# Software pipelining of the shared node-product stage (transpose, copy back, multiply, take) in the GNN kernel, with its semaphore offsets, and removal of two unused names

A Trainium2 kernel in raw Bass, reviewed for correctness before it was run.

## The reference

~~~python
import numpy as np
import jax
import jax.numpy as jnp
def _softmax(x, axis=-1):
    return jax.nn.softmax(x, axis=axis)
def _gelu(x):
    return jax.nn.gelu(x, approximate=True)
def _silu(x):
    return jax.nn.silu(x)
def _sigmoid(x):
    return jax.nn.sigmoid(x)
def _layernorm(x, axis=-1, eps=1e-05):
    m = jnp.mean(x, axis=axis, keepdims=True)
    v = jnp.var(x, axis=axis, keepdims=True)
    return (x - m) / jnp.sqrt(v + eps)
def _scatter_add(tgt, idx, src, axis=0):
    return tgt.at[idx].add(src)
def _segment_sum(src, seg, n):
    return jax.ops.segment_sum(src, seg, n)
kernel_name = 'mk_gnn_preln_d4_gnn_r8_b5bb7b'
def setup_inputs(seed: int=0):
    np.random.seed(seed)
    _w = jnp.asarray
    def _rec_inputs():
        import jax
        import jax.numpy as jnp
        _gk = jax.random.key(seed)
        x = -0.0001006 + 1 * jax.random.normal(jax.random.fold_in(_gk, 1), (12500, 48), jnp.float32)
        src = jax.random.randint(jax.random.fold_in(_gk, 2), (400000,), 0, 12500, jnp.int32)
        dst = jax.random.randint(jax.random.fold_in(_gk, 3), (400000,), 0, 12500, jnp.int32)
        _o = jnp.argsort(dst, stable=True)
        src = src[_o]
        dst = dst[_o]
        edge_attr_40 = jax.random.uniform(jax.random.fold_in(_gk, 13), (400000, 40), jnp.float32, 0.0, 1)
        edge_type_4 = jax.random.randint(jax.random.fold_in(_gk, 15), (400000,), 0, 4, jnp.int32)
        edge_weight = jax.random.uniform(jax.random.fold_in(_gk, 16), (400000,), jnp.float32, 0.0, 6.99999)
        node_type_119 = jax.random.randint(jax.random.fold_in(_gk, 17), (12500,), 0, 119, jnp.int32)
        node_vec = jax.random.uniform(jax.random.fold_in(_gk, 18), (12500,), jnp.float32, 0.0, 1.49999)
        return (x, src, dst, edge_attr_40, edge_type_4, edge_weight, node_type_119, node_vec)
    x, src, dst, edge_attr_40, edge_type_4, edge_weight, node_type_119, node_vec = _rec_inputs()
    def _L0_gnn_setup():
        import jax, jax.numpy as jnp
        import numpy as np
        N_NODES = 12500
        N_EDGES = 200000
        IN_FEAT = 48
        OUT_FEAT = 48
        key = jax.random.key(seed)
        k_h, k_src, k_dst, k_tw, k_tb, k_pw, k_pb = jax.random.split(key, 7)
        lim = 1.0 / np.sqrt(IN_FEAT)
        return {'h': jax.random.normal(k_h, (N_NODES, IN_FEAT), dtype=jnp.float32), 'theta_w': jax.random.uniform(k_tw, (OUT_FEAT, IN_FEAT), jnp.float32, -lim, lim), 'theta_b': jax.random.uniform(k_tb, (OUT_FEAT,), jnp.float32, -lim, lim), 'phi_w': jax.random.uniform(k_pw, (OUT_FEAT, IN_FEAT), jnp.float32, -lim, lim), 'phi_b': jax.random.uniform(k_pb, (OUT_FEAT,), jnp.float32, -lim, lim), 'src': jax.random.randint(k_src, (N_EDGES,), 0, N_NODES, dtype=jnp.int64), 'dst': jax.random.randint(k_dst, (N_EDGES,), 0, N_NODES, dtype=jnp.int64)}
    _L0_gnn_all = _L0_gnn_setup()
    _L0_gnn_in = {k: v for k, v in _L0_gnn_all.items() if k in ('theta_w', 'theta_b', 'phi_w', 'phi_b')}
    del _L0_gnn_all
    def _L1_gnn_setup():
        import jax, jax.numpy as jnp
        import numpy as np
        CUTOFF = 6.0
        LN_EPS = 1e-05
        key = jax.random.key(seed)
        ks = jax.random.split(key, 16)
        N, E, H, R, NEL, G = (6250, 100000, 48, 40, 119, 32)
        inp = {'h': jax.random.normal(ks[0], (N, H), jnp.float32), 'edge_index': jax.random.randint(ks[1], (2, E), 0, N, jnp.int64), 'edge_attr': jax.random.uniform(ks[2], (E, R), jnp.float32), 'distances': jax.random.uniform(ks[3], (E,), jnp.float32) * 7.0, 'atom_z': jax.random.randint(ks[4], (N,), 0, NEL, jnp.int64), 'node_mult': jax.random.uniform(ks[5], (N,), jnp.float32) + 0.5, 'batch': jnp.zeros((N,), jnp.int64), 'W1': jax.random.normal(ks[6], (H, R), jnp.float32) / np.sqrt(R), 'b1': jax.random.normal(ks[7], (H,), jnp.float32) * 0.01, 'W2': jax.random.normal(ks[8], (H, H), jnp.float32) / np.sqrt(H), 'b2': jax.random.normal(ks[9], (H,), jnp.float32) * 0.01, 'emb': jax.random.normal(ks[10], (NEL, G), jnp.float32) * 0.01, 'adaptW': jax.random.normal(ks[11], (G, G), jnp.float32) * 0.01, 'gamma': jnp.ones((H,), jnp.float32), 'beta': jnp.zeros((H,), jnp.float32)}
        return inp
    _L1_gnn_all = _L1_gnn_setup()
    _L1_gnn_in = {k: v for k, v in _L1_gnn_all.items() if k in ('W1', 'b1', 'W2', 'b2', 'emb', 'adaptW', 'gamma', 'beta')}
    del _L1_gnn_all
    def _L2_gnn_setup():
        import jax, jax.numpy as jnp
        import numpy as np
        N_NODES = 12500
        N_EDGES = 200000
        C_IN = 48
        C_OUT = 48
        key = jax.random.key(seed)
        k_x, k_e, k_w = jax.random.split(key, 3)
        x = jax.random.normal(k_x, (N_NODES, C_IN), dtype=jnp.float32)
        edge_index = jax.random.randint(k_e, (2, N_EDGES), 0, N_NODES, dtype=jnp.int64)
        W = jax.random.normal(k_w, (C_IN, C_OUT), dtype=jnp.float32) * (1.0 / np.sqrt(C_IN))
        b = jnp.zeros((C_OUT,), dtype=jnp.float32)
        return {'x': x, 'edge_index': edge_index, 'W': W, 'b': b}
    _L2_gnn_all = _L2_gnn_setup()
    _L2_gnn_in = {k: v for k, v in _L2_gnn_all.items() if k in ('W', 'b')}
    del _L2_gnn_all
    def _L3_gnn_setup():
        import jax, jax.numpy as jnp
        import numpy as np
        N_NODES = 12500
        N_EDGES = 200000
        D_IN = 48
        D_OUT = 48
        N_REL = 4
        key = jax.random.key(seed)
        k1, k2, k3, k4, k5, k6 = jax.random.split(key, 6)
        h = jax.random.normal(k1, (N_NODES, D_IN), dtype=jnp.float32)
        norm_vals = jax.random.uniform(k2, (N_EDGES,), dtype=jnp.float32)
        W = jax.random.normal(k3, (N_REL * D_IN, D_OUT), dtype=jnp.float32) * 0.05
        b = jax.random.normal(k4, (D_OUT,), dtype=jnp.float32) * 0.05
        edge_index = jax.random.randint(k5, (2, N_EDGES), 0, N_NODES, dtype=jnp.int64)
        edge_relation = jax.random.randint(k6, (N_EDGES,), 0, N_REL, dtype=jnp.int32)
        return {'h': h, 'norm_vals': norm_vals, 'W': W, 'b': b, 'edge_index': edge_index, 'edge_relation': edge_relation}
    _L3_gnn_all = _L3_gnn_setup()
    _L3_gnn_in = {k: v for k, v in _L3_gnn_all.items() if k in ('W', 'b')}
    del _L3_gnn_all
    return {'x': x, 'src': src, 'dst': dst, 'edge_attr_40': edge_attr_40, 'edge_type_4': edge_type_4, 'edge_weight': edge_weight, 'node_type_119': node_type_119, 'node_vec': node_vec, 'L0_gnn_theta_w': _L0_gnn_in['theta_w'], 'L0_gnn_theta_b': _L0_gnn_in['theta_b'], 'L0_gnn_phi_w': _L0_gnn_in['phi_w'], 'L0_gnn_phi_b': _L0_gnn_in['phi_b'], 'L1_gnn_W1': _L1_gnn_in['W1'], 'L1_gnn_b1': _L1_gnn_in['b1'], 'L1_gnn_W2': _L1_gnn_in['W2'], 'L1_gnn_b2': _L1_gnn_in['b2'], 'L1_gnn_emb': _L1_gnn_in['emb'], 'L1_gnn_adaptW': _L1_gnn_in['adaptW'], 'L1_gnn_gamma': _L1_gnn_in['gamma'], 'L1_gnn_beta': _L1_gnn_in['beta'], 'L2_gnn_W': _L2_gnn_in['W'], 'L2_gnn_b': _L2_gnn_in['b'], 'L3_gnn_W': _L3_gnn_in['W'], 'L3_gnn_b': _L3_gnn_in['b']}
def reference(x, src, dst, edge_attr_40, edge_type_4, edge_weight, node_type_119, node_vec, L0_gnn_theta_w, L0_gnn_theta_b, L0_gnn_phi_w, L0_gnn_phi_b, L1_gnn_W1, L1_gnn_b1, L1_gnn_W2, L1_gnn_b2, L1_gnn_emb, L1_gnn_adaptW, L1_gnn_gamma, L1_gnn_beta, L2_gnn_W, L2_gnn_b, L3_gnn_W, L3_gnn_b):
    import jax
    import jax.numpy as jnp
    def _L0_gnn_ref(h, theta_w, theta_b, phi_w, phi_b, src, dst):
        import jax, jax.numpy as jnp
        import numpy as np
        N_NODES = 12500
        N_EDGES = 200000
        IN_FEAT = 48
        OUT_FEAT = 48
        phi_all = h @ phi_w.T + phi_b
        diff = h[dst] - h[src]
        e = diff @ theta_w.T + theta_b + phi_all[src]
        out = jax.ops.segment_max(e, dst, num_segments=N_NODES)
        out = jnp.where(jnp.isneginf(out), 0.0, out)
        return out
    def _L1_gnn_ref(h, edge_index, edge_attr, distances, atom_z, node_mult, batch, W1, b1, W2, b2, emb, adaptW, gamma, beta):
        import jax, jax.numpy as jnp
        import numpy as np
        CUTOFF = 6.0
        LN_EPS = 1e-05
        src, dst = (edge_index[0], edge_index[1])
        N = h.shape[0]
        gate = jax.nn.silu(edge_attr @ W1.T + b1) @ W2.T + b2
        ei = emb[atom_z[src]]
        ej = emb[atom_z[dst]]
        adapt_logit = jnp.sum(ei * (ej @ adaptW.T), axis=-1, keepdims=True)
        gate = gate + adapt_logit
        cw = jnp.where(distances < CUTOFF, 0.5 * (jnp.cos(jnp.pi * distances / CUTOFF) + 1.0), 0.0)
        mj = node_mult[dst]
        msg = gate * h[dst] * (cw * mj)[:, None]
        agg = jax.ops.segment_sum(msg, src, num_segments=N)
        tot = jax.ops.segment_sum(mj, src, num_segments=N)
        agg = agg / jnp.clip(tot, 1e-08, None)[:, None]
        x = h + agg
        mu = jnp.mean(x, axis=-1, keepdims=True)
        var = jnp.mean(jnp.square(x - mu), axis=-1, keepdims=True)
        return (x - mu) / jnp.sqrt(var + LN_EPS) * gamma + beta
    def _L2_gnn_ref(x, edge_index, W, b):
        import jax, jax.numpy as jnp
        import numpy as np
        N_NODES = 12500
        N_EDGES = 200000
        C_IN = 48
        C_OUT = 48
        N = x.shape[0]
        loops = jnp.arange(N, dtype=edge_index.dtype)
        src = jnp.concatenate([edge_index[0], loops])
        dst = jnp.concatenate([edge_index[1], loops])
        deg = jax.ops.segment_sum(jnp.ones(src.shape, dtype=x.dtype), dst, num_segments=N)
        dinv = jnp.where(deg > 0, jax.lax.rsqrt(deg), 0.0)
        norm = dinv[src] * dinv[dst]
        h = x @ W
        msg = h[src] * norm[:, None]
        out = jax.ops.segment_sum(msg, dst, num_segments=N)
        return out + b
    def _L3_gnn_ref(h, norm_vals, W, b, edge_index, edge_relation):
        import jax, jax.numpy as jnp
        import numpy as np
        N_NODES = 12500
        N_EDGES = 200000
        D_IN = 48
        D_OUT = 48
        N_REL = 4
        n_nodes = h.shape[0]
        dst = edge_index[0]
        src = edge_index[1]
        hs = h[src]
        outs = []
        for r in range(N_REL):
            w = jnp.where(edge_relation == r, norm_vals, jnp.float32(0.0))
            msg = hs * w[:, None]
            outs.append(jax.ops.segment_sum(msg, dst, num_segments=n_nodes))
        hcat = jnp.concatenate(outs, axis=1)
        return hcat @ W + b
    edge_index = jnp.stack([src, dst])
    batch0 = jnp.zeros((12500,), jnp.int32)
    h = jnp.maximum(_layernorm(x, axis=-1), 0.0)
    x = x + _L0_gnn_ref(h, L0_gnn_theta_w, L0_gnn_theta_b, L0_gnn_phi_w, L0_gnn_phi_b, src, dst)
    h = jnp.maximum(_layernorm(x, axis=-1), 0.0)
    x = x + _L1_gnn_ref(h, edge_index, edge_attr_40, edge_weight, node_type_119, node_vec, batch0, L1_gnn_W1, L1_gnn_b1, L1_gnn_W2, L1_gnn_b2, L1_gnn_emb, L1_gnn_adaptW, L1_gnn_gamma, L1_gnn_beta)
    h = jnp.maximum(_layernorm(x, axis=-1), 0.0)
    x = x + _L2_gnn_ref(h, edge_index, L2_gnn_W, L2_gnn_b)
    h = jnp.maximum(_layernorm(x, axis=-1), 0.0)
    x = x + _L3_gnn_ref(h, edge_weight, L3_gnn_W, L3_gnn_b, edge_index, edge_type_4)
    return x
_drawn_inputs = setup_inputs
def setup_inputs(seed=0):
    import zlib
    import numpy as np
    out = dict(_drawn_inputs(seed))
    spreads = {'L1_gnn_gamma': (1.0, 0.2), 'L1_gnn_beta': (0.0, 0.1), 'L2_gnn_b': (0.0, 0.1)}
    factors = {'edge_attr_40': 8.0,
     'node_vec': 8.0,
     'L1_gnn_b1': 64.0,
     'L1_gnn_b2': 32.825,
     'L1_gnn_emb': 64.0,
     'L1_gnn_adaptW': 64.0,
     'L3_gnn_b': 8.0}
    for name, (base, spread) in spreads.items():
        noise = np.random.default_rng([zlib.crc32(name.encode()), seed]).standard_normal(out[name].shape)
        drawn = base * np.exp(spread * noise) if base else spread * noise
        out[name] = jnp.asarray(drawn.astype(out[name].dtype))
    for name, factor in factors.items():
        out[name] = (out[name] * factor).astype(out[name].dtype)
    return out
~~~

## The kernel before

This version passed the check below.

Parts that the change does not touch are left out, as marked.

~~~python
from contextlib import ExitStack
import concourse.bass as bass
from concourse import mybir
ALU = mybir.AluOpType
ACT = mybir.ActivationFunctionType
F32 = mybir.dt.float32
BF16 = mybir.dt.bfloat16
I32 = mybir.dt.int32
AX = mybir.AxisListType.X
P = 128
H = 48
A = 40
EM = 32
NZ = 119
NR = 4
N = 12500
E = 400000
NB = -(-N // P)
NP = NB * P
LAST = N - (NB - 1) * P
J = E // P
B = 24
NI = J // (2 * B)
TAIL = J - 2 * NI * B
T = 3328
BT = 26
NT = T // (2 * BT)
SR = 3250
XR = 3380
TP = T + 2 * BT
W0 = H + EM
WX = H + 1 + EM
WM = -(-3 * (H + 1) // 2)
WR = WM + 3
FMAX = 3.4028234663852886e38
EPS = 1e-5
PI = 3.141592653589793
JP = J + 2 * B
assert J * P == E and 2 * NI * B + TAIL == J and T >= J + 2 * NB and 2 * NT * BT == T
assert SR % (2 * NI) == XR % (2 * NI) == 0 and XR >= T and SR * P >= E + NP
class Steps:
    def __init__(self, eng, sem):
        self.eng, self.sem, self.n, self.base = eng, sem, 0, 0
    def __call__(self, ins):
        ins.then_inc(self.sem, 1)
        self.n += 1
        self.eng.wait_ge(self.sem, self.base + self.n)
    def wait_last(self, behind=0):
        self.n += 1
        self.eng.wait_ge(self.sem, self.base + (self.n - behind))
    def enter(self, i, per_turn):
        self.before, self.per_turn = self.n, per_turn
        self.base, self.n = i * per_turn + self.before, 0
    def leave(self, turns):
        assert self.n == self.per_turn, self.n
        self.base, self.n = 0, self.before + turns * self.per_turn
def bc(ap, dim, n):
    shape = list(ap.shape)
    shape[dim] = n
    return ap.to_broadcast(shape)
def nodes(dram):
    return dram.rearrange("(b p) c -> p b c", p=P)
class Shared:
    pass
def load_resident(nc, c, sem):
    d, r = c.d, c.r
    s_w, s_res, s_edge, s_edge_free, s_fill, s_iota, s_const, s_v, s_pe = (
        sem(n) for n in ("weight_loaded", "resident_loaded", "edge_loaded", "edge_cleared", "fill", "iota", "const", "load_dve", "load_pe"))
    with (
        nc.sbuf_tensor("iota_i", [P, P], I32) as iota_i,
        nc.sbuf_tensor("iota_p", [P, 1], I32) as iota_p,
        nc.sbuf_tensor("fall_scratch", [P, J], BF16) as scratch,
        nc.sbuf_tensor("falls", [P, 1], F32) as falls,
        nc.psum_tensor("falls_ps", [P, 512], F32) as falls_ps,
# ... lines 75 to 128 left out
def first_segments(nc, c, sem):
    r = c.r
    s_v, s_pe = sem("first_dve"), sem("first_pe")
    with (
        nc.sbuf_tensor("len_scratch", [P, J], BF16) as scratch,
        nc.sbuf_tensor("small", [P, 8], F32) as small,
        nc.sbuf_tensor("diag", [P, P], F32) as diag,
        nc.psum_tensor("full_ps", [P, 512], F32) as full_ps,
# ... lines 137 to 172 left out
    if relu:
        step(v.scalar_tensor_tensor(h, h, 0.0, rstd, ALU.max, ALU.mult))
    else:
        step(v.tensor_tensor(h, h, rstd, ALU.mult))
def root(nc, act, dve_ready, count, act_sem, stat):
    act.wait_ge(dve_ready, count)
    act.activation(stat[:, 2, :], stat[:, 1, :], ACT.Sqrt).then_inc(act_sem, 1)
class NodeProduct:
    CB = 4
    TURNS = (NB // CB) // 2
    def __init__(self, nc, ctx, sem, name, rhs, width):
        self.rhs, self.width = rhs, width
        self.place = ctx.enter_context(nc.sbuf_tensor(name + "_h", [P, 2, self.CB, H], F32))
        self.hT = ctx.enter_context(nc.sbuf_tensor(name + "_hT", [H, 2, self.CB * P], F32))
        self.tp = [ctx.enter_context(nc.psum_tensor(f"{name}_tp{s}", [H, self.CB * P], F32)) for s in range(2)]
        self.banks = 1 if width <= P else 2
        self.per = self.CB // self.banks
        self.out = [[ctx.enter_context(nc.psum_tensor(f"{name}_o{s}{k}", [P, self.per, 512 // self.per], F32))
                     for k in range(self.banks)] for s in range(2)]
        self.placed, self.turned, self.back, self.made, self.taken, self.pe_go = (
            sem(f"{name}_{n}") for n in ("placed", "turned", "back", "made", "taken", "pe_go"))
    def chunks(self, eng, body):
        with eng.Fori(0, self.TURNS) as i:
            for s in range(2):
                body(i * 2 + s, s, self.CB)
        body(2 * self.TURNS, 0, NB - 2 * self.CB * self.TURNS)
    def on_tensor(self, pe, ident):
        def chunk(g, s, nb):
            pe.wait_ge(self.placed, g + 1)
            pe.wait_ge(self.back, g + 1)
            pe.sem_inc(self.pe_go, 1)
            for b in range(nb):
                last = pe.transpose(self.tp[s][:, b * P:(b + 1) * P], self.place[:, s, b, :], ident[:, :])
            last.then_inc(self.turned, 1)
            pe.wait_ge(self.back, g + 3)
            for b in range(nb):
                k, o = divmod(b, self.per)
                last = pe.matmul(self.out[s][k][:, o, 0:self.width], lhsT=self.hT[:, s, b * P:(b + 1) * P], rhs=self.rhs,
                                 start=True, stop=True)
            last.then_inc(self.made, 1)
        self.chunks(pe, chunk)
    def on_scalar(self, act):
        act.sem_inc(self.back, 2)
        def chunk(g, s, nb):
            act.wait_ge(self.made, g + 1)
            act.wait_ge(self.turned, g + 1)
            act.activation(self.hT[:, s, 0:nb * P], self.tp[s][:, 0:nb * P], ACT.Copy).then_inc(self.back, 1)
        self.chunks(act, chunk)
    def on_vector(self, v, h, take):
        v.sem_inc(self.made, 2)
        def put(g, s, nb):
            v.tensor_scalar(self.place[:, s, 0:nb, :], h[:, bass.ds(g * self.CB, nb), :], 1.0, None, ALU.mult).then_inc(self.placed, 1)
        def get(g, s, nb):
            v.wait_ge(self.made, g + 3)
            rows = [self.out[s][k][:, 0:min(self.per, nb - k * self.per), 0:self.width] for k in range(-(-nb // self.per))]
            take(g, s, nb, rows).then_inc(self.taken, 1)
            v.wait_ge(self.taken, g + 1)
        with v.Fori(0, self.TURNS) as i:
            for s in range(2):
                put(i * 2 + s, s, self.CB)
            for s in range(2):
                get(i * 2 + s, s, self.CB)
        rest = NB - 2 * self.CB * self.TURNS
        put(2 * self.TURNS, 0, rest)
        get(2 * self.TURNS, 0, rest)
def layer0_tables(nc, c, sem):
    d, r = c.d, c.r
    NCH, CB = 7, 14
    CW = CB * P
    with ExitStack() as ctx:
        sb = lambda n, s, t=F32: ctx.enter_context(nc.sbuf_tensor(n, s, t))
        stat = sb("ln_stat", [P, 4, NB])
        wT = sb("w0T", [H, 2 * H])
        phiT = sb("phiT", [H, H])
        bias = sb("bias0", [P, 2, H])
        emb, embT, adT, embs = sb("emb", [NZ, EM]), sb("embT", [EM, NZ]), sb("adaptT", [EM, EM]), sb("embs", [NZ, 2 * EM])
        zrow, zhot = sb("zrow", [NZ, 2, CW], I32), sb("zhot", [NZ, 2, CW])
        rows = sb("rows0", [P, NB, W0])
        zps = [ctx.enter_context(nc.psum_tensor(f"zps{k}", [P, 7, 2 * EM], F32)) for k in range(2)]
        ld, zld, v_s, ready, rt, hs, ps, zh, zm, zt, wr = (
            sem(n) for n in ("l0_weights", "l0_types", "l0_dve", "l0_var", "l0_root", "l0_h", "l0_small_pe", "l0_hot", "l0_hot_mm",
                             "l0_hot_taken", "l0_rows_written"))
        np0 = NodeProduct(nc, ctx, sem, "n0", wT[:, :], 2 * H)
        block = ctx.enter_context(nc.Block())
        @block.sync
        def _(sp):
            sp.dma_start(wT[:, H:], d.theta_w.rearrange("o i -> i o")).then_inc(ld, 16)
            sp.dma_start(phiT[:, :], d.phi_w.rearrange("o i -> i o")).then_inc(ld, 16)
            sp.dma_start(embT[:, :], d.emb.rearrange("z k -> k z")).then_inc(ld, 16)
            sp.dma_start(adT[:, :], d.adaptW.rearrange("o i -> i o")).then_inc(ld, 16)
            sp.dma_start(emb[:, :], d.emb).then_inc(ld, 16)
            sp.dma_start(bias[:, 0, :], bcast_row(d.theta_b)).then_inc(ld, 16)
# ... lines 265 to 277 left out
        def _(v):
# ... lines 279 to 287 left out
            for k in range(NCH):
# ... lines 289 to 294 left out
                for q in range(2):
                    v.wait_ge(zm, 2 * k + q + 1)
                    b = k * CB + q * 7
                    step(v.tensor_copy(rows[:, b:b + 7, H:], zps[q][:, :, 0:EM]))
                    step(v.tensor_copy(r.e2[:, b:b + 7, :], zps[q][:, :, EM:]))
# ... lines 300 to 302 left out
            np0.on_vector(v, r.a, take)
            v.wait_ge(v_s, step.n + 2 * np0.TURNS + 1)
            v.sem_inc(wr, 1)
        @block.scalar
# ... lines 307 to 310 left out
        def _(pe):
# ... lines 312 to 314 left out
            for k in range(NCH):
                pe.wait_ge(zh, k + 1)
                for q in range(2):
                    if k >= 1:
                        pe.wait_ge(v_s, 11 + 4 * (k - 1) + 2 * (q + 1))
                    for b in range(7):
                        o = (q * 7 + b) * P
                        last = pe.matmul(zps[q][:, b, :], lhsT=zhot[:, k % 2, o:o + P], rhs=embs[:, :], start=True, stop=True)
                    last.then_inc(zm, 1)
            np0.on_tensor(pe, r.ident)
def bcast_row(ap, n=P):
    row = ap.rearrange("(o f) -> o f", o=1)
    return row.to_broadcast([n, row.shape[1]])
def sort_by_dst(nc, c, sem):
    d, r = c.d, c.r
    GB = 25
    GN = J // GB
    assert GB * GN == J
    F = 8
    with ExitStack() as ctx:
        sb = lambda n, s, t=F32: ctx.enter_context(nc.sbuf_tensor("so_" + n, s, t))
# ... lines 336 to 340 left out
        ps = ctx.enter_context(nc.psum_tensor("so_ps", [P, 2, 256], F32))
# ... lines 342 to 360 left out
        for digit in range(2):
            name = f"so{digit}_"
            dv, counted, based = sem(name + "dve"), sem(name + "counted"), sem(name + "based")
            with nc.Block() as block:
# ... lines 365 to 370 left out
                def _(v):
# ... lines 372 to 378 left out
                    step(v.memset(pos[:, :], 0.0))
                    with v.Fori(0, P) as b:
                        step.enter(b, 1)
                        step(v.tensor_scalar(mask[:, :], key[:, :], r.iota[:, bass.ds(b, 1)], 0.0, ALU.is_equal, ALU.add,
# ... lines 383 to 389 left out
                    step(v.scalar_tensor_tensor(here[:, :], start[:, :], -1.0, ps[:, 1, 0:P], ALU.add, ALU.add))
                    with v.Fori(0, P) as b:
                        step.enter(b, 4)
                        step(v.tensor_scalar(mask[:, :], key[:, :], r.iota[:, bass.ds(b, 1)], None, ALU.is_equal))
# ... lines 394 to 400 left out
            with nc.Block() as block:
                @block.vector
                def _(v):
                    step = Steps(v, dv2)
                    step(v.memset(rec[:, :, :], 0.0))
                    with v.Fori(0, GN) as i:
                        step.enter(i, 6)
                        cols, shifted = bass.ds(i * GB, GB), bass.ds(i * GB + 1, GB)
# ... lines 409 to 415 left out
                def _(gp):
                    with gp.Fori(0, GN) as i:
                        gp.wait_ge(ready, i + 1)
                        gp.sem_inc(go, 1)
# ... lines 420 to 465 left out
def gather_reduce(nc, c, sem, name, table, width, state_dram, largest):
    d, r = c.d, c.r
    first = largest
    HB = B // 2
    QB = 4
    TA = NI - NB // 2
    assert TA * 2 * QB >= NB and TA * 2 * QB <= P and NB % 2 == 0
    with ExitStack() as ctx:
        sb = lambda n, s, t=F32: ctx.enter_context(nc.sbuf_tensor(name + n, s, t))
# ... lines 475 to 479 left out
        if first:
# ... lines 481 to 488 left out
            cnt_ps = ctx.enter_context(nc.psum_tensor(name + "cnt_ps", [P, 512], F32))
            base_ps = ctx.enter_context(nc.psum_tensor(name + "base_ps", [P, 2, 256], F32))
# ... lines 491 to 494 left out
        def _(gp):
            def gather(s, nb):
                for b in range(nb):
                    gp.indirect_dma_start(ring[:, s, b, :], None, table,
                                          bass.IndirectOffsetOnAxis(ap=idx[:, s, b:b + 1], axis=0)).then_inc(gathered[s], 16)
            with gp.Fori(0, NI) as i:
                for s in range(2):
                    gp.wait_ge(idx_ready, i * 2 + (s + 1))
                    gp.sem_inc(pool_go, 1)
                    gather(s, B)
            gp.wait_ge(idx_ready, 2 * NI + 1)
            gather(0, TAIL)
        @block.sync
        def _(sp):
# ... lines 509 to 514 left out
            def store(g, s, nb):
# ... lines 516 to 519 left out
                sp.dma_start(state_v[:, bass.ds(g * B, nb), :], state[:, s, 0:nb, :]).then_inc(stored[s], 16)
            with sp.Fori(0, NI) as i:
                for s in range(2):
                    store(i * 2 + s, s, B)
            store(2 * NI, 0, TAIL)
            for s in range(2):
                sp.wait_ge(stored[s], 16 * (NI + 2 - s))
# ... lines 527 to 529 left out
        def _(v):
# ... lines 531 to 565 left out
            if first:
# ... lines 567 to 570 left out
                step(v.tensor_copy(key[:, :], keyi))
            def turn(i, extra):
                for s in range(2):
                    reduce(i, s, B)
# ... lines 575 to 579 left out
            if not first:
                with v.Fori(0, NI) as i:
                    step.enter(i, 2 * (B + 1))
                    turn(i, None)
                step.leave(NI)
                reduce(NI, 0, TAIL)
            else:
                def count_blocks(i, s):
# ... lines 588 to 591 left out
                def rank_block(i, s):
# ... lines 593 to 596 left out
                    step(v.tensor_tensor(r.pos, r.pos, scan[:, :], ALU.add))
                with v.Fori(0, TA) as i:
                    step.enter(i, 2 * (B + 4 + QB))
                    turn(i, count_blocks)
                step.leave(TA)
                v.sem_inc(counted, 1)
# ... lines 603 to 612 left out
                step(v.memset(r.pos, 0.0))
                with v.Fori(TA, NI) as i:
                    step.enter(i - TA, 2 * (B + 4 + 4))
                    turn(i, rank_block)
                step.leave(NI - TA)
                reduce(NI, 0, TAIL)
                v.wait_ge(pe_done, 1)
                step(v.tensor_copy(r.deg[:, :], cnt_ps[:, 0:NB]))
# ... lines 621 to 624 left out
        if first:
            @block.scalar
            def _(act):
# ... lines 628 to 631 left out
                act.wait_ge(zero_ready, 2)
                with act.Fori(0, NI) as i:
                    for s in range(2):
                        keep(i, s, B)
                        for array, rows, width in ((d.spread, SR, WX), (d.records, XR, WR)):
                            part = rows // (2 * NI) * width
                            act.dma_start(array.rearrange("(p j) c -> p (j c)", p=P)[:, bass.ds((i * 2 + s) * part, part)],
                                          zero[:, 0:part]).then_inc(zeroed, 16)
                keep(NI, 0, TAIL)
                act.wait_ge(zeroed, 64 * NI)
            @block.tensor
            def _(pe):
                pe.wait_ge(zero_ready, 2)
                pe.matmul(cnt_ps[:, 0:NB], lhsT=zb[:, :], rhs=zb[:, 0:NB], start=True, stop=False, skip_group_check=True)
                def columns(i, s, half, nb):
                    pe.wait_ge(hot_ready, i * 4 + (2 * s + half + 1))
                    for b in range(nb):
                        last = pe.matmul(cnt_ps[:, 0:NB], lhsT=hot[:, half, b, 0:P], rhs=hot[:, half, b, P:], start=False, stop=False,
                                         skip_group_check=True)
                    last.then_inc(hot_used, 1)
                def turns(lo, hi):
                    with pe.Fori(lo, hi) as i:
                        for s in range(2):
                            for half in range(2):
                                columns(i, s, half, HB)
                turns(0, TA)
                pe.wait_ge(counted, 1)
                pe.matmul(base_ps[:, 0, 0:P], lhsT=r.ones[:, :], rhs=cnt[:, :], start=True, stop=True)
                pe.matmul(base_ps[:, 1, 0:P], lhsT=r.before[:, :], rhs=cnt[:, :], start=True, stop=True).then_inc(base_made, 1)
                turns(TA, NI)
                columns(NI, 0, 0, TAIL)
                pe.matmul(cnt_ps[:, 0:NB], lhsT=zb[:, :], rhs=zb[:, 0:NB], start=False, stop=True, skip_group_check=True).then_inc(pe_done, 1)
def mend_and_take(nc, c, sem, name, state_dram, largest, ends, out):
    d, r = c.d, c.r
    with ExitStack() as ctx:
        sb = lambda n, s, t=F32: ctx.enter_context(nc.sbuf_tensor(name + n, s, t))
        last, lastT, flagT, carry, carried, row = (sb("last", [P, H]), sb("lastT", [H, P]), sb("flagT", [H, P]), sb("carry", [H, P + 1]),
                                                   sb("carried", [P, H]), sb("row", [P, H]))
        tps = ctx.enter_context(nc.psum_tensor(name + "t", [P, 512], F32))
        t2s = ctx.enter_context(nc.psum_tensor(name + "t2", [P, 512], F32))
        ld, rd, dv, pt, mended, taken, started, stored = (sem(f"{name}_{n}") for n in ("last", "row", "dve", "pe", "mended", "taken", "started", "stored"))
        block = ctx.enter_context(nc.Block())
        @block.sync
        def _(sp):
            sp.dma_start(last[:, :], state_dram[0:E, :].rearrange("(p j) c -> p j c", p=P)[:, J - 1, :]).then_inc(ld, 16)
            sp.wait_ge(ld, 16)
        @block.tensor
        def _(pe):
            pe.wait_ge(ld, 16)
            pe.transpose(tps[0:H, 0:P], last[:, :], r.ident[:, :]).then_inc(pt, 1)
            pe.wait_ge(started, 1)
            pe.transpose(t2s[:, 0:H], carry[:, 0:P], r.ident[0:H, 0:H]).then_inc(pt, 1)
        @block.vector
        def _(v):
            step = Steps(v, dv)
            if largest:
                step(v.tensor_scalar(flagT[:, :], r.full[:, :], 2.0, -1.0, ALU.mult, ALU.add))
                step(v.tensor_scalar(flagT[:, :], flagT[:, :], FMAX, None, ALU.mult))
            else:
                step(v.tensor_copy(flagT[:, :], r.full[:, :]))
            neutral = -FMAX if largest else 0.0
# ... lines 693 to 703 left out
        def _(gp):
# ... lines 705 to 708 left out
            for b in range(NB):
                gp.indirect_dma_start(out[:, b, :], None, state_dram, bass.IndirectOffsetOnAxis(ap=ends[:, b:b + 1], axis=0)).then_inc(taken, 16)
            gp.wait_ge(taken, 16 * NB)
def rows_of_dst(nc, c, sem):
    r = c.r
    with (
        nc.sbuf_tensor("rd_a", [P, 5, NB], F32) as w,
        nc.sbuf_tensor("rd_node", [P, NB], I32) as node,
        nc.psum_tensor("rd_ps", [P, 2, 256], F32) as ps,
# ... lines 718 to 741 left out
def layer0_finish(nc, c, sem):
    d, r = c.d, c.r
    with ExitStack() as ctx:
        took = ctx.enter_context(nc.sbuf_tensor("took0", [P, NB, H], F32))
        mend_and_take(nc, c, sem, "m0", d.state, True, r.ends, took)
        stat = ctx.enter_context(nc.sbuf_tensor("stat1", [P, 4, NB], F32))
        rows = ctx.enter_context(nc.sbuf_tensor("rows1", [P, NB, WX], F32))
# ... lines 749 to 796 left out
def layer1_edges(nc, c, sem):
    d, r = c.d, c.r
    SB = 8
    KB = B // SB
    with ExitStack() as ctx:
        sb = lambda n, s, t=F32: ctx.enter_context(nc.sbuf_tensor("e1" + n, s, t))
        spread, attr, emb = sb("spread", [P, 2, B, WX]), sb("attr", [P, 2, B, A]), sb("emb", [P, 2, B, EM])
        row = sb("row", [P, 2, B, WX])
        same = sb("same", [P, 2, B])
        prod, logit, coef, gate, lo = sb("prod", [P, B, EM]), sb("logit", [P, B]), sb("coef", [P, B]), sb("gate", [P, SB, H]), sb("lo", [P, B], I32)
        rec, slot = sb("rec", [P, 2, B, WR]), sb("slot", [P, 2, B], I32)
        message = sb("message", [P, B, H + 1])
# ... lines 809 to 811 left out
        ps = lambda n: [ctx.enter_context(nc.psum_tensor(f"e1{n}{s}", [P, 512], F32)) for s in range(2)]
        tp, hp, gp_ps = ps("tp"), ps("hp"), ps("gp")
        two = lambda n: [sem(f"e1_{n}{s}") for s in range(2)]
        spread_in, attr_in, emb_in, scattered = two("spread_in"), two("attr_in"), two("emb_in"), two("scattered")
        (w_in, cleared, first_row, spread_used, emb_used, turned, turned_back, hid, act_done, gated, gate_used, rec_ready, pool_go,
         dv, sp_go) = (sem("e1_" + n) for n in ("w_in", "cleared", "first_row", "spread_used", "emb_used", "turned", "turned_back",
                                              "hid", "act_done", "gated", "gate_used", "rec_ready", "pool_go", "dve", "sp_go"))
        block = ctx.enter_context(nc.Block())
        @block.sync
        def _(sp):
# ... lines 822 to 831 left out
            def load(g, s, nb):
                sp.wait_ge(turned, g * KB + 1)
                sp.sem_inc(sp_go, 1)
                with sp.If(unsorted > 0):
# ... lines 836 to 841 left out
                sp.dma_start(emb[:, s, 0:nb, :], emb_v[:, bass.ds(g * B, nb), :]).then_inc(emb_in[s], 16)
            with sp.Fori(0, NI) as i:
                for s in range(2):
                    load(i * 2 + s, s, B)
            load(2 * NI, 0, TAIL)
            for s in range(2):
                for q in (attr_in, spread_in, emb_in):
# ... lines 849 to 851 left out
        def _(pe):
# ... lines 853 to 857 left out
            def group(i, s, nb):
                pe.wait_ge(attr_in[s], i * 16 + 16)
                for k in range(-(-nb // SB)):
# ... lines 861 to 863 left out
                    for m in range(pairs):
                        b = k * SB + 2 * m
                        last = pe.transpose(tp[q][0:2 * A, m * P:(m + 1) * P], attr[:, s, b:b + 2, :].rearrange("p b a -> p (b a)"), r.ident[:, :])
                    last.then_inc(turned, 1)
                    pe.wait_ge(turned_back, u + 3)
                    pe.wait_ge(act_done, u + 1)
# ... lines 870 to 872 left out
                    for m in range(pairs):
                        last = pe.matmul(gp_ps[q][:, m * 2 * H:(m + 1) * 2 * H], lhsT=hidden[:, q, m * P:(m + 1) * P], rhs=w2[:, :],
                                         start=True, stop=True)
                    last.then_inc(gated, 1)
            with pe.Fori(0, NI) as i:
                for s in range(2):
# ... lines 879 to 881 left out
        def _(act):
# ... lines 883 to 885 left out
            def group(i, s, nb):
                for k in range(-(-nb // SB)):
                    u, q = i * (2 * KB) + (s * KB + k), (s * KB + k) % 2
                    n = min(SB // 2, -(-(nb - k * SB) // 2)) * P
                    act.wait_ge(hid, u + 1)
                    act.wait_ge(turned, u + KB + 2)
                    act.activation(attrT[:, q, 0:n], tp[q][0:2 * A, 0:n], ACT.Copy).then_inc(turned_back, 1)
                    act.wait_ge(gated, u + 1)
# ... lines 894 to 900 left out
        def _(gp):
# ... lines 902 to 911 left out
            scatter(0, TAIL)
            gp.wait_ge(scattered[0], 16 * (NI * B + TAIL))
            gp.wait_ge(scattered[1], 16 * NI * B)
        @block.vector
# ... lines 916 to 971 left out
def tile_blocks(nc, c, sem):
    r = c.r
    W = 512
    assert r.offset.shape[1] % W == 0
    with (
        nc.sbuf_tensor("tb_tile", [P, T // BT * 16], I32) as tile,
        nc.sbuf_tensor("tb_ge", [P, T // BT * 16], F32) as ge,
        nc.sbuf_tensor("tb_first", [P, P], F32) as first,
        nc.psum_tensor("tb_ft", [P, 512], F32) as ft,
        nc.psum_tensor("tb_n", [P, 2, 512], F32) as cnt,
        nc.Block() as block,
    ):
        it, pt, dv = sem("tb_iota"), sem("tb_pe"), sem("tb_dve")
        @block.gpsimd
        def _(gp):
            gp.iota(tile[:, :], pattern=[[BT, T // BT], [2, 16]], base=0, channel_multiplier=0).then_inc(it, 1)
        @block.tensor
        def _(pe):
# ... lines 990 to 1008 left out
def sum_by_src(nc, c, sem, name, table, accs, width):
# ... lines 1010 to 1012 left out
    RS = 4 if lay1 else 2
    TURNS = T // BT // RS
    HT = BT // 2
    assert TURNS * RS * BT == T
    with ExitStack() as ctx:
        sb = lambda n, s, t=F32: ctx.enter_context(nc.sbuf_tensor(name + n, s, t))
# ... lines 1019 to 1021 left out
        NPARTS = 3 if lay1 else 1
        banks = [[ctx.enter_context(nc.psum_tensor(f"{name}ps{s}{k}", [P, 512], F32)) for k in range(2)] for s in range(2)]
# ... lines 1024 to 1027 left out
        if not lay1:
            idx, small = sb("idx", [P, 2, BT], I32), sb("small", [P, 2, BT])
        block = ctx.enter_context(nc.Block())
        def sums(s, k):
            return banks[s][k // 10][:, k % 10 * width:(k % 10 + 1) * width]
        def groups(eng, body):
            with eng.Fori(0, TURNS) as i:
                for q in range(RS):
                    body(i, q, i * RS + q)
        if lay1:
            @block.sync
            def _(sp):
                rec_v = d.records.rearrange("(p j) c -> p j c", p=P)
                def load(i, q, g):
# ... lines 1042 to 1044 left out
                    sp.sem_inc(sp_go, 1)
                    sp.dma_start(ring[:, q, :, :], rec_v[:, bass.ds(g * BT, BT), :]).then_inc(landed[q], 16)
                groups(sp, load)
                load(TURNS, 0, TURNS * RS)
                for q in range(RS):
                    sp.wait_ge(landed[q], 16 * (TURNS + (q == 0)))
            @block.scalar
            def _(act):
                act.sem_inc(kept, 2 * RS)
                def finish(i, q, g):
                    act.wait_ge(landed[q], i * 16 + 16)
                    act.wait_ge(summed, i * (2 * RS) + (2 * q + 6))
                    for k in range(HT):
                        last = act.activation(hot[:, 2 * (q % 2) + 1, k, :], r.iota[:, :], ACT.Abs, bias=ring[:, q, HT + k, WM + 2:WM + 3], scale=-1.0)
                    last.then_inc(abs_done, 1)
                    cols = bass.ds(g * BT, BT)
                    act.activation(r.w3[:, cols], ring[:, q, :, WM], ACT.Copy)
                    act.activation(r.row3[:, cols], ring[:, q, :, WM + 1], ACT.Copy)
# ... lines 1063 to 1067 left out
        else:
            @block.gpsimd
            def _(gp):
                def gather(i, q, g):
                    gp.wait_ge(idx_ready, i * RS + (q + 1))
                    gp.sem_inc(go, 1)
                    for b in range(BT):
                        gp.indirect_dma_start(ring[:, q, b, :], None, table,
                                              bass.IndirectOffsetOnAxis(ap=idx[:, q, b:b + 1], axis=0)).then_inc(landed[q], 16)
                groups(gp, gather)
        @block.tensor
        def _(pe):
            pe.sem_inc(summed, 8)
            def products(i, q, g):
                pe.wait_ge(landed[q], (i + 1) * (16 if lay1 else 16 * BT))
                pe.wait_ge(free, g + 1)
                for half in range(2):
                    pe.wait_ge(hot_ready[half], g + 1)
                    for k in range(HT):
                        b = half * HT + k
                        for part in range(NPARTS):
                            last = pe.matmul(sums(q % 2, b // 2), lhsT=hot[:, 2 * (q % 2) + half, k, :],
                                             rhs=parts[:, q, b, part * width:(part + 1) * width],
                                             start=b % 2 == 0 and part == 0, stop=b % 2 == 1 and part == NPARTS - 1)
                    last.then_inc(summed, 1)
            groups(pe, products)
        @block.vector
        def _(v):
            step = Steps(v, dv)
            v.sem_inc(free, 2)
            def onehots(i, q, g):
                if lay1:
# ... lines 1100 to 1102 left out
                    return
                step(v.tensor_scalar(small[:, 0, :], r.lo3[:, bass.ds(g * BT, BT)], 1.0, None, ALU.mult))
                step(v.tensor_scalar(small[:, 1, :], r.w3[:, bass.ds(g * BT, BT)], 1.0, None, ALU.mult))
                for half in range(2):
                    for k in range(HT):
                        b = half * HT + k
                        last = v.tensor_scalar(hot[:, 2 * q + half, k, :], r.iota[:, :], small[:, 0, b:b + 1], small[:, 1, b:b + 1],
                                               ALU.is_equal, ALU.mult)
                    last.then_inc(hot_ready[half], 1)
                v.wait_ge(hot_ready[1], g + 1)
            def stage(g, s):
                v.tensor_scalar(idx[:, s, :], r.row3[:, bass.ds(g * BT, BT)], 0.0, None, ALU.add).then_inc(idx_ready, 1)
            for part in accs:
                step(v.memset(part[:, :, :], 0.0))
# ... lines 1117 to 1124 left out
            def add(i, q, g):
                onehots(i + (q + 1) // RS, (q + 1) % RS, g + 1)
                offs = load_offsets(nc, v, r.offset, g)
                v.wait_ge(summed, g * 2 + 10)
                for k in range(BT // 2):
                    part = flat[k % lanes][:, bass.ds(offs[k], width)]
                    v.tensor_tensor(part, part, sums(q % 2, k), ALU.add).then_inc(dv, 1)
                    step.wait_last(behind=0 if k == BT // 2 - 1 else lanes - 1)
                v.sem_inc(free, 1)
                if not lay1:
                    stage(g + 2, q)
            with v.Fori(0, TURNS) as i:
                step.enter(i, RS * (BT // 2 + (0 if lay1 else 2)))
                for q in range(RS):
                    add(i, q, i * RS + q)
            step.leave(TURNS)
def layer1_finish(nc, c, sem, acc):
    d, r = c.d, c.r
    with ExitStack() as ctx:
        sb = lambda n, s, t=F32: ctx.enter_context(nc.sbuf_tensor("f1" + n, s, t))
# ... lines 1145 to 1147 left out
        ld, dv, ready, rt, done, wr = (sem("f1_" + n) for n in ("w_in", "dve", "var", "root", "done", "written"))
        prod = NodeProduct(nc, ctx, sem, "n2", w[:, :], H)
        block = ctx.enter_context(nc.Block())
        @block.sync
# ... lines 1152 to 1160 left out
        def _(v):
# ... lines 1162 to 1177 left out
            def take(g, s, nb, rows):
                return v.tensor_tensor(r.a[:, bass.ds(g * prod.CB, nb), :], rows[0], bc(r.dinv[:, bass.ds(g * prod.CB, nb)].unsqueeze(2), 2, H), ALU.mult)
            prod.on_vector(v, r.a, take)
            v.sem_inc(done, 1)
        @block.scalar
        def _(act):
            for k in range(3):
                root(nc, act, ready, k + 1, rt, stat)
            prod.on_scalar(act)
        @block.tensor
        def _(pe):
            pe.wait_ge(ld, 48)
            prod.on_tensor(pe, r.ident)
def layer2_finish(nc, c, sem):
    d, r = c.d, c.r
    with ExitStack() as ctx:
        sb = lambda n, s, t=F32: ctx.enter_context(nc.sbuf_tensor("f2" + n, s, t))
        took = sb("took", [P, NB, H])
        mend_and_take(nc, c, sem, "m2", d.state2, False, r.ends, took)
        stat, b, w = sb("stat", [P, 4, NB]), sb("b", [P, 1, H]), sb("w", [H, NR * H])
        y = sb("y", [P, 2, NodeProduct.CB, NR * H])
        ld, dv, ready, rt = (sem("f2_" + n) for n in ("w_in", "dve", "var", "root"))
        wr = [sem(f"f2_written{s}") for s in range(2)]
        prod = NodeProduct(nc, ctx, sem, "n3", w[:, :], NR * H)
        block = ctx.enter_context(nc.Block())
        @block.sync
        def _(sp):
            sp.dma_start(w[:, :].rearrange("i (r o) -> i r o", r=NR), d.W_3.rearrange("(r i) o -> i r o", r=NR)).then_inc(ld, 16)
            sp.dma_start(b[:, 0, :], bcast_row(d.b_2)).then_inc(ld, 16)
            sp.wait_ge(ld, 32)
            rows_v = d.rows3.rearrange("(b p r) c -> p b (r c)", p=P, r=NR)
            for s in range(2):
                sp.sem_inc(wr[s], 16)
            def chunk(g, s, nb):
                sp.wait_ge(prod.taken, g + 1)
                sp.dma_start(rows_v[:, bass.ds(g * prod.CB, nb), :], y[:, s, 0:nb, :]).then_inc(wr[s], 16)
            prod.chunks(sp, chunk)
            sp.wait_ge(wr[0], 16 * (prod.TURNS + 2))
            sp.wait_ge(wr[1], 16 * (prod.TURNS + 1))
        @block.vector
        def _(v):
            step = Steps(v, dv)
            has = stat[:, 0, :]
            step(v.tensor_scalar(has, r.deg[:, :], 0.0, None, ALU.is_gt))
            step(v.tensor_tensor(took[:, :, :], took[:, :, :], bc(has.unsqueeze(2), 2, H), ALU.mult))
            step(v.tensor_tensor(r.a[:, :, :], r.a[:, :, :], took[:, :, :], ALU.add))
            step(v.tensor_tensor(r.a[:, :, :], r.a[:, :, :], bc(r.dinv[:, :].unsqueeze(2), 2, H), ALU.mult))
            v.wait_ge(ld, 32)
            step(v.tensor_tensor(r.a[:, :, :], r.a[:, :, :], bc(b[:, :, :], 1, NB), ALU.add))
            step(v.tensor_tensor(r.x[:, :, :], r.x[:, :, :], r.a[:, :, :], ALU.add))
            layernorm_relu(nc, v, step, (rt, 1), ready, r.a[:, :, :], r.x[:, :, :], took[:, :, :], stat)
            def take(g, s, nb, rows):
                v.wait_ge(wr[s], (g - s) * 8 + 16)
                for k, part in enumerate(rows):
                    n = part.shape[1]
                    last = v.tensor_copy(y[:, s, k * prod.per:k * prod.per + n, :], part)
                return last
            prod.on_vector(v, r.a, take)
        @block.scalar
        def _(act):
            root(nc, act, ready, 1, rt, stat)
            prod.on_scalar(act)
        @block.tensor
        def _(pe):
            pe.wait_ge(ld, 32)
            prod.on_tensor(pe, r.ident)
def layer3_finish(nc, c, sem, acc):
    d, r = c.d, c.r
    ld, dv = sem("f3_b_in"), sem("f3_dve")
    with nc.sbuf_tensor("f3b", [P, 1, H], F32) as b, nc.Block() as block:
# ... lines 1248 to 1257 left out
def gnn(nc, x, src, dst, edge_attr_40, edge_type_4, edge_weight, node_type_119, node_vec, theta_w, theta_b, phi_w, phi_b,
# ... lines 1259 to 1265 left out
    def dram(name, shape):
        return nc.dram_tensor(name, shape, F32, kind="Internal").ap()
# ... lines 1268 to 1278 left out
    with ExitStack() as ctx:
        ctx.enter_context(nc.allow_non_contiguous_dma("small loads, one value at a time"))
        used = []
        def sem(name):
            used.append(nc.alloc_semaphore(name=name))
# ... lines 1284 to 1288 left out
        def res(name, shape, t=F32):
            return ctx.enter_context(nc.sbuf_tensor("r_" + name, shape, t))
# ... lines 1291 to 1318 left out
        layer1_edges(nc, c, sem)
        r.offset = res("offset", [1, T // BT * 16], I32)
        tile_blocks(nc, c, sem)
        with nc.sbuf_tensor("acc1", [P, NB, H + 1], F32) as acc_even:
# ... lines 1323 to 1332 left out
        with nc.sbuf_tensor("acc3", [P, NB, H + 1], F32) as acc:
# ... lines 1334 to 1336 left out
_INS = ['x', 'src', 'dst', 'edge_attr_40', 'edge_type_4', 'edge_weight', 'node_type_119', 'node_vec', 'L0_gnn_theta_w',
        'L0_gnn_theta_b', 'L0_gnn_phi_w', 'L0_gnn_phi_b', 'L1_gnn_W1', 'L1_gnn_b1', 'L1_gnn_W2', 'L1_gnn_b2', 'L1_gnn_emb',
        'L1_gnn_adaptW', 'L1_gnn_gamma', 'L1_gnn_beta', 'L2_gnn_W', 'L2_gnn_b', 'L3_gnn_W', 'L3_gnn_b']
_OUTS = [((12500, 48), 'float32')]
def kernel(**inputs):
# ... lines 1342 to 1347 left out
    for name in _INS:
        a = _np.ascontiguousarray(inputs[name])
        arrays[f"in_{name}_dram"] = a
        args.append(nc.dram_tensor(f"in_{name}_dram", a.shape, _mybir.dt.from_np(a.dtype), kind="ExternalInput").ap())
    for i, (shape, dtype) in enumerate(_OUTS):
        dt = _mybir.dt.from_np(_np.dtype(dtype))
        args.append(nc.dram_tensor(f"out_{i}_dram", shape, dt, kind="ExternalOutput").ap())
# ... lines 1355 to 1359 left out
~~~

## The change

The node product puts four node blocks at a time into a staging tile, transposes them on the tensor engine, copies them back on the scalar engine, multiplies by the layer's weights and lets the vector engine take the result. The change overlaps these stages. The tensor engine transposes chunk g+1 before it multiplies chunk g, and the vector engine stages chunk g+2 before it takes chunk g. `taken` now starts at two credits, so that it also guards the product banks against being overwritten, and the one outside reader of that semaphore is moved by the same offset.

~~~diff
--- before.py
+++ after.py
@@ -23,9 +23,8 @@
 NI = J // (2 * B)
 TAIL = J - 2 * NI * B
 T = 3328
 BT = 26
-NT = T // (2 * BT)
 SR = 3250
 XR = 3380
 TP = T + 2 * BT
 W0 = H + EM
@@ -35,9 +34,9 @@
 FMAX = 3.4028234663852886e38
 EPS = 1e-5
 PI = 3.141592653589793
 JP = J + 2 * B
-assert J * P == E and 2 * NI * B + TAIL == J and T >= J + 2 * NB and 2 * NT * BT == T
+assert J * P == E and 2 * NI * B + TAIL == J and T >= J + 2 * NB
 assert SR % (2 * NI) == XR % (2 * NI) == 0 and XR >= T and SR * P >= E + NP
 class Steps:
     def __init__(self, eng, sem):
         self.eng, self.sem, self.n, self.base = eng, sem, 0, 0
@@ -196,22 +195,28 @@
             for s in range(2):
                 body(i * 2 + s, s, self.CB)
         body(2 * self.TURNS, 0, NB - 2 * self.CB * self.TURNS)
     def on_tensor(self, pe, ident):
-        def chunk(g, s, nb):
+        def turn(g, s, nb):
             pe.wait_ge(self.placed, g + 1)
-            pe.wait_ge(self.back, g + 1)
             pe.sem_inc(self.pe_go, 1)
             for b in range(nb):
                 last = pe.transpose(self.tp[s][:, b * P:(b + 1) * P], self.place[:, s, b, :], ident[:, :])
             last.then_inc(self.turned, 1)
+        def multiply(g, s, nb):
             pe.wait_ge(self.back, g + 3)
+            pe.wait_ge(self.taken, g + 1)
             for b in range(nb):
                 k, o = divmod(b, self.per)
                 last = pe.matmul(self.out[s][k][:, o, 0:self.width], lhsT=self.hT[:, s, b * P:(b + 1) * P], rhs=self.rhs,
                                  start=True, stop=True)
             last.then_inc(self.made, 1)
-        self.chunks(pe, chunk)
+        turn(0, 0, self.CB)
+        with pe.Fori(0, self.TURNS) as i:
+            for s in range(2):
+                turn(i * 2 + (s + 1), 1 - s, self.CB)
+                multiply(i * 2 + s, s, self.CB)
+        multiply(2 * self.TURNS, 0, NB - 2 * self.CB * self.TURNS)
     def on_scalar(self, act):
         act.sem_inc(self.back, 2)
         def chunk(g, s, nb):
             act.wait_ge(self.made, g + 1)
@@ -219,23 +224,30 @@
             act.activation(self.hT[:, s, 0:nb * P], self.tp[s][:, 0:nb * P], ACT.Copy).then_inc(self.back, 1)
         self.chunks(act, chunk)
     def on_vector(self, v, h, take):
         v.sem_inc(self.made, 2)
+        v.sem_inc(self.taken, 2)
         def put(g, s, nb):
             v.tensor_scalar(self.place[:, s, 0:nb, :], h[:, bass.ds(g * self.CB, nb), :], 1.0, None, ALU.mult).then_inc(self.placed, 1)
         def get(g, s, nb):
             v.wait_ge(self.made, g + 3)
             rows = [self.out[s][k][:, 0:min(self.per, nb - k * self.per), 0:self.width] for k in range(-(-nb // self.per))]
             take(g, s, nb, rows).then_inc(self.taken, 1)
-            v.wait_ge(self.taken, g + 1)
-        with v.Fori(0, self.TURNS) as i:
+            v.wait_ge(self.taken, g + 3)
+        last = 2 * self.TURNS
+        rest = NB - last * self.CB
+        put(0, 0, self.CB)
+        put(1, 1, self.CB)
+        with v.Fori(0, self.TURNS - 1) as i:
             for s in range(2):
-                put(i * 2 + s, s, self.CB)
-            for s in range(2):
+                v.wait_ge(self.turned, i * 2 + (s + 1))
+                put((i + 1) * 2 + s, s, self.CB)
                 get(i * 2 + s, s, self.CB)
-        rest = NB - 2 * self.CB * self.TURNS
-        put(2 * self.TURNS, 0, rest)
-        get(2 * self.TURNS, 0, rest)
+        v.wait_ge(self.turned, last - 1)
+        put(last, 0, rest)
+        get(last - 2, 0, self.CB)
+        get(last - 1, 1, self.CB)
+        get(last, 0, rest)
 def layer0_tables(nc, c, sem):
     d, r = c.d, c.r
     NCH, CB = 7, 14
     CW = CB * P
@@ -661,9 +673,9 @@
                 turns(TA, NI)
                 columns(NI, 0, 0, TAIL)
                 pe.matmul(cnt_ps[:, 0:NB], lhsT=zb[:, :], rhs=zb[:, 0:NB], start=False, stop=True, skip_group_check=True).then_inc(pe_done, 1)
 def mend_and_take(nc, c, sem, name, state_dram, largest, ends, out):
-    d, r = c.d, c.r
+    r = c.r
     with ExitStack() as ctx:
         sb = lambda n, s, t=F32: ctx.enter_context(nc.sbuf_tensor(name + n, s, t))
         last, lastT, flagT, carry, carried, row = (sb("last", [P, H]), sb("lastT", [H, P]), sb("flagT", [H, P]), sb("carry", [H, P + 1]),
                                                    sb("carried", [P, H]), sb("row", [P, H]))
@@ -1208,9 +1220,9 @@
             rows_v = d.rows3.rearrange("(b p r) c -> p b (r c)", p=P, r=NR)
             for s in range(2):
                 sp.sem_inc(wr[s], 16)
             def chunk(g, s, nb):
-                sp.wait_ge(prod.taken, g + 1)
+                sp.wait_ge(prod.taken, g + 3)
                 sp.dma_start(rows_v[:, bass.ds(g * prod.CB, nb), :], y[:, s, 0:nb, :]).then_inc(wr[s], 16)
             prod.chunks(sp, chunk)
             sp.wait_ge(wr[0], 16 * (prod.TURNS + 2))
             sp.wait_ge(wr[1], 16 * (prod.TURNS + 1))
~~~

## The check

The check is the build for the chip, then a run in the instruction-level simulator with its race detector on. The run must end, and the outputs must be finite and agree with the reference within bounds. The ways it can end:

A. it passes
B. a data race: two accesses to the same memory (SBUF, PSUM or DRAM) that nothing orders, a PSUM bank conflict among them
C. a semaphore race: a wait that different increments can meet, or an increment or clear that is not ordered with a wait and can change what the wait sees
D. deadlock or hang: instructions wait on each other for ever, whether the build finds the cycle, the simulator stops, or the run times out
E. NaN or inf turns up in an output or on the way
F. wrong values: finite, but they differ from the reference by more than the check allows
G. a read of memory that was never written or still holds another tile's data, or an access out of bounds
H. the build refuses the kernel: no space, an operand or instruction that the hardware rules do not allow, or a check of the builder such as low-precision accumulation
I. the chip stops the program with an error

## The review, before the run

Sizes: NB = 98, CB = 4, TURNS = 12. That gives 24 full chunks and a last chunk, g = 24, of two blocks.

**Staging tile `place`.** The vector engine writes it and the tensor engine reads it. In the loop `put((i + 1) * 2 + s, ...)` writes chunk g and must follow the transposes of g-2, after which `turned` is g-1. The wait `v.wait_ge(self.turned, i * 2 + (s + 1))` is exactly g-1. For the last put, `last - 1` = 23 means turn(22) has finished. `turn` waits for `placed` >= g+1, and puts run 0, 1, 2..23, 24. Safe.

**Transpose banks `tp`.** The wait `back >= g+1` was dropped from `turn`, so this needs proof. turn(g) overwrites what the scalar engine read for g-2, after which `back` is (g-2)+3 = g+1. In the new order multiply(g-2) always precedes turn(g), and it waits for `back` >= (g-2)+3. turn(1) follows turn(0) with no multiply between them, but uses the untouched second bank. Safe.

**Tail width.** The last loop step calls `turn(24, 0, CB)` with four blocks although put(24) wrote two. Blocks 2 and 3 hold chunk 22's finite data, already ordered by `placed`. The scalar copy and the multiply use only two blocks, and the scalar read of chunk 22 is over because multiply(22) saw `back` >= 25. Wasted work only.

**`hT`.** The scalar engine overwrites it for g after `made >= g+1`. multiply(g-2) leaves `made` at g+1 with the initial two. Safe.

**Product banks `out`.** multiply(g) overwrites what take(g-2) read. `taken` starts at 2, so take(g-2) leaves g+1, which is what `pe.wait_ge(self.taken, g + 1)` asks. Every `tp` and `out` tensor fills its own 2 KiB bank. Work on `tp`, or on `out`, that overlaps on two engines is on opposite `s`, so no bank is shared.

**`taken` counts.** There are 25 takes plus 2, a final value of 27. The vector engine's own wait is g+3, and layer 2's store moved to `prod.taken, g + 3`; at g = 24 both ask 27. All increments come from the vector engine in program order, as `back` already does on the scalar engine. `made` has two sources, but multiply(0) cannot run before the scalar engine has seen the vector engine's two credits.

**Deadlock.** get(0) needs multiply(0), which follows turn(1) and so needs put(1), already done before the loop. In general get(g) needs put(g+1), issued one step earlier. At the end put(24) precedes get(22), while turn(24) is first needed for get(23). No cycle.

**Layer 2 output `y`.** take(g) waits for `wr[s]` >= (g-s)*8+16. For g = 22, 23 and 24 that is 192, 192 and 208, matching 11, 11 and 12 earlier stores plus the initial 16. Safe.

**In-place takes.** Layer 1 writes `r.a` chunk g while puts read chunk g+2. The regions are disjoint, and put(g) finished before multiply(g). The highest dynamic slice in the loop ends at block 96 of 98.

**Layer 0.** It still makes 25 takes, so `step.n + 2 * np0.TURNS + 1` is unchanged. No visible line outside layer 2 reads `taken`; layer 1 ends through `done`, layer 0 through `wr`.

**Numerics.** The same operations act on the same data.

**Least trust.** The removal of `NT` and of `d` in `mend_and_take` would raise a NameError if an omitted line uses them. The visible code uses `T // BT` and `state_dram`, so both look like dead names. An omitted reader of `taken` with the old offset would be a race; none is suggested.

Chances: A 0.88, B 0.04, C 0.02, D 0.02, E 0.005, F 0.01, G 0.01, H 0.01, I 0.005.

Forecast: A

## The result

The version passed the check.

## Which parts matter

Each of these was run through the same check:

- the change without its part at lines 229 to 237 (from `v.wait_ge(self.taken, g + 1)`) of the kernel before: deadlocked ("DeadlockException: Deadlock detected! / simulate(): machine quiescent with 6 timeline(s) still parked — deadlock: /   core 0 I-1030: parked on SemWait { wait: SyncWait { sync_type: semaphore, id: 112, ant_name: Some("l0_rows_written"), wait_mode: sem_ge_imm, wait_value: Some(1), wait_reg: None }, receive_overhead_ns: 0 }")
- the change without its part at lines 665 to 1212 (from `d, r = c.d, c.r`) of the kernel before: read memory that it had not written, or went out of bounds ("RuntimeError: Attempt to read data for sbuf tensor f2y (id: 137) accessed memory that's potentially conflicting with /   - f1y (line 1156, ")

## Why

**The new order needs puts one chunk ahead.** The tensor engine runs turn(0), turn(1), multiply(0), turn(2), multiply(1), and so on. The vector engine runs put(0), put(1), put(2), get(0), put(3), get(1). multiply(g) stands behind turn(g+1), which waits for `placed` to reach g+2, so put(g+1) must come before get(g) in code order. It does, by one step.

The first run with a part left out shows this is needed. There the vector engine keeps put(0), put(1), get(0), get(1), put(2). On the tensor engine turn(2) stands before multiply(1). get(1) waits for `made` >= 4, which multiply(1) would give. turn(2) waits for `placed` >= 3, which put(2) would give, but put(2) stands behind get(1). Neither moves, and the printed timeline is parked on `l0_rows_written`, which the visible code raises after `np0.on_vector`. The build accepted the cycle; the simulator found it.

**Layer 2's store.** `v.sem_inc(self.taken, 2)` shifts every count, so chunk g is ready at g+3, and the store now waits for `prod.taken, g + 3`. With the old `g + 1`, the first two stores can pass on the credits alone, before take(0) or take(1) has written `y`. The second run shows this: a read of `f2y` was refused because its bytes conflicted with `f1y`. That run also restored `d, r = c.d, c.r`, but the message names the tensor the store reads, and the visible body of `mend_and_take` uses no `d`.

**Product banks.** Before the change, put(g) came after get(g-2), so `placed` also told the tensor engine that the old product had been taken. Now put(g) comes before get(g-2), so the wait in turn(g) no longer shows it. Up to g = 23 the order still follows from turn(g+1), which stands before multiply(g) and waits for put(g+1), and put(g+1) follows get(g-2). Chunk 24 has no turn(25). `pe.wait_ge(self.taken, g + 1)` states the order for each chunk: two credits plus takes 0 to g-2 make g+1. Without the wait, multiply(24) could write the bank take(22) reads; without the credits, multiply(0) would wait on a take that needs it. Neither slip was run.

**Staging tile.** put(g) now runs before get(g-2), so the `made` of multiply(g-2) no longer shows that the transposes of g-2 are over. For g >= 3 the `made` seen in get(g-3) still implies it through the tensor engine's program order, since turn(g-2) stands before multiply(g-3), but put(2) has no get before it. `v.wait_ge(self.turned, i * 2 + (s + 1))` shows it directly, and its value is g-1 for the chunk being put. A value one lower would let put(2) overwrite the tile that turn(0) still reads (not run).

**Transpose banks.** `turn` lost its wait on `back`. For g >= 2, multiply(g-2) precedes turn(g) on the tensor engine and has waited for `pe.wait_ge(self.back, g + 3)` with its own g, which is after the scalar copy of g-2.

**Ends.** The loop has TURNS - 1 = 11 trips, so its last put is chunk 23, ending at block 96 of 98. The first put of a twelfth trip would reach for blocks 96 to 99 (not run). turn(24) transposes four blocks, two of them old data from chunk 22; only two are copied and multiplied. The final `taken` is 27, which get(24) and layer 2's last store both ask for. With the old `g + 1`, on_vector could end before takes 23 and 24 were confirmed, and layer 1 could raise `done` early (not run).

**Not settled.** No run removes a single wait inside the new pipeline, so what each of those waits is needed for rests on reading. No time was printed, so any gain is unknown. In the first run the kept `taken, g + 1` may also have been too weak, but the deadlock came first.

## On a chip

The Trainium skill's PSUM page says that two engines on one bank and quadrant at once raise an error and can give wrong data, without stalling. The code keeps the overlapping chunks in different `tp` and `out` banks and puts the increments that signal completion on the producing instructions, but nothing shown ran on a chip. Whether the overlap saves time there is also open.

## The review in hindsight

The forecast was right. Two steps decided it. The deadlock check stated "get(g) needs put(g+1), issued one step earlier", which is exactly the property missing from the run that deadlocked. The count of `taken` to 27 matched the vector engine's own wait with layer 2's `prod.taken, g + 3`, which is the value missing from the run that failed on `f2y`.

Two small points remain. The review said that an omitted reader of `taken` with the old offset "would be a race". Such a store would indeed be unordered with the take, but when layer 2's own reader was put back to that offset, the check reported a read of bytes conflicting with `f1y`, which is the letter for another tile's data. `y` is first written by take(0), so a store released by the credits can read it before any write; that was visible in the code.

The review also gave its least trust to the removed names `NT` and `d` and to an omitted reader of `taken`. The pass shows no fault from them, and the second run shows that the shifted count in layer 2 is needed, which the review had counted correctly. It showed that the product banks are guarded by the new wait but did not say that up to chunk 23 the order also follows from turn(g+1)'s wait on `placed`, so that chunk 24 is the one that rests on the new wait.

## What to carry to other kernels

When one engine's loop is pipelined, write both engines' orders side by side and check that each producer step comes before the step that blocks on its consumer; changing only one side deadlocked here. When a semaphore gains starting credits, shift every existing reader that waits for finished work by the same amount, readers outside the class included; one left at the old count read a buffer before its first write. When a step moves ahead of another, look for orderings the old sequence gave for free and name the wait that now carries each.
